# A change to a kernel

A Trainium2 kernel in raw Bass. Each change is traced through the code before it is run; then its result is given, and at the end why.

## The inputs

From the reference program:

~~~python
kernel_name = 'mk_macaron_d1_jaxref_r4_5dcc6d'
~~~

The reference program's inputs, by name, type and shape:

~~~text
L0_attn_x: float32 [2, 2048, 256]
L0_attn_Wq: float32 [256, 256]
L0_attn_bq: float32 [256]
L0_attn_Wk: float32 [256, 256]
L0_attn_bk: float32 [256]
L0_attn_Wv: float32 [256, 256]
L0_attn_bv: float32 [256]
L0_attn_Wo: float32 [256, 256]
L0_attn_bo: float32 [256]
L0_ffn_router_w: float32 [4, 256]
L0_ffn_rn_g: float32 [256]
L0_ffn_rn_b: float32 [256]
L0_ffn_w1: float32 [4, 256, 512]
L0_ffn_ln_g: float32 [4, 512]
L0_ffn_ln_b: float32 [4, 512]
L0_ffn_w2: float32 [4, 512, 256]
L0_ffn_on_g: float32 [256]
L0_ffn_on_b: float32 [256]
~~~

## The kernel

This version passes the check below. Parts that the changes do not touch are left out, as marked.

~~~python
from contextlib import ExitStack
import concourse.bass as bass
from concourse import mybir
ALU = mybir.AluOpType
ACT = mybir.ActivationFunctionType
AX = mybir.AxisListType
F32 = mybir.dt.float32
F16 = mybir.dt.float16
U32 = mybir.dt.uint32
I32 = mybir.dt.int32
RMAX = bass.bass_isa.ReduceOp.max
P = 128
# ... lines 13 to 17 left out
S_SHIFT = 2.0 ** -19
STD_SHIFT = 64.0
ROUND = 2.0 ** 23
def macaron_kernel(nc, x, Wq, bq, Wk, bk, Wv, bv, Wo, bo, router_w, rn_g, rn_b, w1, ln_g, ln_b, w2, on_g, on_b, out):
    NB, T, D = x.shape
    E, _, H = w1.shape
    NT = NB * T // P
    KC = D // P
    HC = H // P
    TB = 4
    BT = TB * P
# ... lines 29 to 35 stand in the diff
    TO = 8
    GO = GT // TO
    S2 = 2 * P
    NJ = GT + E - 1
    NP = 2 * NJ
    REG = GT * P + S2
    AHEAD = 5
    R_HS, R_HT, R_SD, R_Y, R_C = 3, 5, 5, 4, 3
    x_t = x.rearrange("b (n p) d -> p (b n) d", p=P)
    out_t = out.rearrange("b (n p) d -> p (b n) d", p=P)
    slots_in = [nc.dram_tensor(f"slots_in{b}", (E * REG, 2 * D), F16).ap() for b in range(2)]
    w2_kept = nc.dram_tensor("w2_kept", (P, 2 * HC * E * D), F16).ap()
    slots_out = [nc.dram_tensor(f"slots_out{b}", (NJ * S2, D), F32).ap() for b in range(2)]
    with ExitStack() as ctx:
        def sb(name, shape, dt=F32):
            return ctx.enter_context(nc.sbuf_tensor(name, shape, dt))
        def sem(name):
            return ctx.enter_context(nc.semaphore(name))
        bank = [ctx.enter_context(nc.psum_tensor(f"bank{i}", [P, 512], F32)) for i in range(8)]
        X = sb("X", [P, NT, D])
        w1h, w1l = ([[sb(f"w1{part}{c}{m}", [P, E, P], F16) for m in range(HC)] for c in range(KC)] for part in "hl")
        w2all = sb("w2all", [P, 2, HC, E, D], F16)
        w2h, w2l = ([w2all[:, part, k] for k in range(HC)] for part in range(2))
        gramh, graml = ([sb(f"gram{part}{c}", [P, E, D], F16) for c in range(KC)] for part in "hl")
        routw = sb("routw", [P, KC, 2 * E], F16)
# ... lines 61 to 63 left out
        identf = sb("identf", [P, P])
        ident16 = sb("ident16", [P, P], F16)
        upper16 = sb("upper16", [P, P], F16)
        ones16 = sb("ones16", [P, P], F16)
# ... lines 68 to 70 left out
        before = sb("before", [P, E, E])
        after = sb("after", [P, E, E])
        jrow = sb("jrow", [P, NJ])
        area = sb("area", [P, 101 * 256])
        def at_kb(kb, shape, dt=F32):
            n = 1
            for k in shape:
                n *= k
            words = n if dt == F32 else n // 2
            assert 256 * kb + words <= 101 * 256
            v = area[:, int(256 * kb):int(256 * kb) + words]
            v = v if dt == F32 else v.bitcast(dt)
            names = "abcdef"[:len(shape)]
            if len(shape) == 1:
                return v
            return v.rearrange(f"p ({' '.join(names)}) -> p {' '.join(names)}", **dict(zip(names, shape)))
# ... lines 87 to 113 left out
        acc1 = at_kb(91, [R_C, D])
        hTa2 = at_kb(94, [2, 2 * KC, P], F16)
# ... lines 116 to 135 stand in the diff
        rngc = sb("rngc", [P, KC])
        rnbc = sb("rnbc", [P, KC])
# ... lines 138 to 153 left out
        epsq, bscale, kappa, aev, iys, gscale = (sc[:, k:k + 1] for k in (0, 1, 2, 4, 5, 7))
        qc, q1, qr, q2, qa, sa = (q[:, k:k + 1] for k in range(6))
        wTh = sb("wTh", [P, 3, KC, D], F16)
        wTl = sb("wTl", [P, 3, KC, D], F16)
        woT = sb("woT", [P, KC, D])
# ... lines 159 to 165 stand in the diff
        xve = sb("xve", [P, GQ, TB])
        xrs = sb("xrs", [P, GQ, TB])
# ... lines 168 to 222 left out
        l_att = sem("l_att")
        l_w1 = [sem(f"l_w1_{e}") for e in range(E)]
        l_x = [sem(f"l_x{k}") for k in range(NBLK)]
# ... lines 226 to 244 left out
        (b_h2, b_U, b_var, b_ve, b_sd, b_s12, b_sdT, b_sdr, b_A, b_Rh, b_Rl, b_O, b_Y) = (
            sem("b_" + n) for n in (
                "h2", "gram_psum", "var", "var_guarded", "stds", "std_parts", "std_T_psum",
                "std_row", "hid_psum", "relu_high", "relu_low", "out_psum", "out_scaled"))
        (c_ya, c_acc, c_mv, c_rs, c_x) = (sem("c_" + n) for n in (
# ... lines 250 to 264 stand in the diff
        m_w2 = sem("w2_kept_and_back")
        dve_done = sem("dve_done")
        pool_done = sem("pool_done")
        block = ctx.enter_context(nc.Block())
        def wait(eng, s, value):
            if value > 0:
                eng.wait_ge(s, value)
# ... lines 272 to 335 left out
        def _(sp):
# ... lines 337 to 340 left out
            for e in range(E):
                sp.dma_start(w128[:, e], w1[e, P:P + 1].to_broadcast([P, H])).then_inc(l_w128, 16)
# ... lines 343 to 348 left out
            for d, v in ((ong, on_g), (onb, on_b)):
                sp.dma_start(d[:, :], v.rearrange("(a n) -> a n", a=1).to_broadcast([P, D])).then_inc(l_on, 16)
            for k in range(GQ, NBLK):
                load_x(k)
            for k, v in enumerate((bq, bk)):
                sp.dma_start(bqk[:, k, :], v.rearrange("(c p) -> p c", p=P),
                             allow_slow_non_contiguous=True).then_inc(l_att, 16)
            for d, v in ((bvB, bv), (boB, bo)):
                sp.dma_start(d[:, :], v.rearrange("(a n) -> a n", a=1).to_broadcast([P, D])).then_inc(l_att, 16)
            def pads(G):
# ... lines 359 to 362 left out
                for e in range(E):
                    row = sp.value_load(padp[0:1, G % 2, e:e + 1], min_val=0, max_val=(E - 1) * REG + GT * P)
                    sp.dma_start(slots_in[G % 2][bass.ds(row, S2), :].rearrange("(s p) d -> p s d", p=P),
                                 zrow[:, :].unsqueeze(1).to_broadcast([P, 2, 2 * D])).then_inc(sc_p[G % 2], 16)
# ... lines 367 to 383 left out
            def store_slots(p, k):
                G, J = group(p)
                S = 2 * p + k
                sp.wait_ge(b_Y, S + 1)
# ... lines 388 to 391 left out
            def mixture(f):
                p0, p1 = f * NP, (f + 1) * NP
                for p in range(p0, p0 + AHEAD):
# ... lines 395 to 402 stand in the diff
                else:
                    sp.wait_ge(m_w2, 16)
# ... lines 405 to 410 left out
                        load_slots(p + AHEAD)
                store_slots(p1 - 1, 0)
# ... lines 413 to 419 stand in the diff
                    sp.dma_start(qx[rows, c % 2, j], qp[rows, :, :, cols]).then_inc(a_qx[c % 2], 16)
            def turn_row(i):
# ... lines 422 to 425 left out
            def attention():
                sp.wait_ge(a_zero, 1)
                expand(0)
                expand(1)
                for c in range(NT):
# ... lines 431 to 437 left out
            for i in range(NT):
                sp.wait_ge(c_x, NT + i + 1)
                sp.dma_start(out_t[:, i, :], X[:, i, :]).then_inc(s_out, 16)
            sp.wait_ge(s_out, 16 * NT)
        @block.gpsimd
        def _(pool):
            step = Steps(pool, pool_done)
            step(pool.memset(identf[:, :], 0.0))
            step(pool.affine_select(out=identf[:, :], in_=identf[:, :], compare_op=ALU.not_equal, fill=1.0,
                                    base=0, pattern=[[-1, P]], channel_multiplier=1))
# ... lines 448 to 459 left out
            pool.tensor_copy(ident16[:, :], identf[:, :])
            step(pool.memset(upper16[:, :], 1.0))
            step(pool.affine_select(out=upper16[:, :], in_=upper16[:, :], compare_op=ALU.is_gt, fill=0.0,
                                    base=0, pattern=[[1, P]], channel_multiplier=-1))
            step(pool.memset(before[:, :, :], 1.0))
            step(pool.affine_select(out=before[:, :, :], in_=before[:, :, :], compare_op=ALU.is_ge, fill=0.0,
                                    base=-1, pattern=[[1, E], [-1, E]], channel_multiplier=0))
            step(pool.tensor_scalar(after[:, :, :], before[:, :, :], -1.0, 1.0, ALU.mult, ALU.add))
            pool.iota(regbase[:, :], pattern=[[REG, E]], base=0, channel_multiplier=0,
                      allow_small_or_imprecise_dtypes=True)
            pool.iota(jrow[:, :], pattern=[[1, NJ]], base=0, channel_multiplier=0,
# ... lines 471 to 478 stand in the diff
                                        base=base, pattern=[[jd, HPC], [0, HD]], channel_multiplier=cm))
# ... lines 480 to 482 left out
            def quad_again(Q):
                pool.wait_ge(r_v2, Q + 1)
                cols = slice(Q % GQ * TB, (Q % GQ + 1) * TB)
                pool.tensor_tensor(r2[:, cols], r2t[:, Q % GQ], nhalf[:, :], ALU.pow).then_inc(r_r2, 1)
# ... lines 487 to 499 left out
            def pair_std(p):
                pool.wait_ge(b_ve, p + 1)
                wait(pool, b_Y, 2 * (p - R_SD + 1))
                pool.tensor_tensor(stds[:, p % R_SD], vare[:, p % 2].unsqueeze(2).to_broadcast([P, 2, 2]),
                                   expo[:, :].unsqueeze(1).to_broadcast([P, 2, 2]), ALU.pow).then_inc(b_sd, 1)
# ... lines 505 to 568 left out
            def gather_last(t):
                if t == 0:
                    for r in range(R_Y):
                        pool.wait_ge(st_y[r], 16 * uses(4 * NP, r, R_Y))
                    pool.wait_ge(r_pos, 4)
                for k, d in enumerate((yA3, yB3)):
# ... lines 575 to 577 left out
            def last_rstd(k):
                pool.wait_ge(c_mv, 3 * GT + k + 1)
                ts = slice(TB * k, TB * (k + 1))
                pool.tensor_tensor(ars3[:, ts], ave3[:, ts], nhalf[:, :], ALU.pow).then_inc(c_rs, 1)
            def clear():
# ... lines 583 to 589 stand in the diff
                f = xf
                me, qe, mo, qo = (ost[:, :, k] for k in (1, 2, 4, 5))
                pool.tensor_tensor(f[:, 0], me, mo, ALU.add)
                pool.tensor_tensor(f[:, 1], me, mo, ALU.subtract)
# ... lines 594 to 603 left out
            def add_bias(n):
                wait(pool, s_h, n + 1)
                xt = X[:, n * TB:(n + 1) * TB, :]
                pool.tensor_tensor(xt, xt, boB[:, :].unsqueeze(1).to_broadcast([P, TB, D]),
                                   ALU.add).then_inc(a_xb, 1)
# ... lines 609 to 641 stand in the diff
                        quad_again(quad_in(c - 3))
# ... lines 643 to 652 left out
        def _(dve):
            step = Steps(dve, dve_done)
            def quad_norm(Q):
# ... lines 656 to 658 left out
                else:
                    dve.wait_ge(a_x, TB * (k + 1))
# ... lines 661 to 677 left out
            def row_low(i):
                dve.wait_ge(r_hh, i + 1)
                dve.tensor_tensor(rows_of(i)[:, 1], h_of(i), rows_of(i)[:, 0], ALU.subtract).then_inc(r_hl, 1)
            def logits(O):
# ... lines 682 to 691 left out
                dve.tensor_tensor(lgd[:, :, :], lgc[:, :, :], lmax[:, :].unsqueeze(2).to_broadcast([P, TO, E]),
                                  ALU.subtract).then_inc(r_lgd, 1)
# ... lines 694 to 1090 left out
            def hT_low(n):
                for c in range(KC):
                    wait(dve, s_hTh, KC * n + (c + 1))
# ... lines 1094 to 1100 stand in the diff
                last.then_inc(p_mx, 1)
            def attention_scales():
# ... lines 1103 to 1114 left out
                dve.tensor_scalar(iys, sc[:, 6:7], qi[:, 5:6], 1.0 / S_SHIFT, ALU.mult, ALU.mult)
                dve.tensor_scalar(bqk[:, :, :], bqk[:, :, :], sa, None, ALU.mult)
                dve.tensor_scalar(bvB[:, :], bvB[:, :], sa, None, ALU.mult).then_inc(p_q, 1)
            def weight_low(k):
                dve.wait_ge(a_wh, k + 1)
                dve.scalar_tensor_tensor(out=wTl[:, k].rearrange("p c n -> p (c n)"), in0=bank[6 + k % 2][:, :],
                                         scalar=qa, in1=wTh[:, k].rearrange("p c n -> p (c n)"),
                                         op0=ALU.mult, op1=ALU.subtract).then_inc(a_wl, 1)
            def query_low(n):
# ... lines 1124 to 1130 stand in the diff
                    rows = slice(2 * j, 2 * j + 2)
                    dve.tensor_tensor(ktok[:, n % 2, 1, rows].rearrange("p t d -> p (t d)"), bank[6 + j][:, :],
                                      ktok[:, n % 2, 0, rows].rearrange("p t d -> p (t d)"),
                                      ALU.subtract).then_inc(a_ktl, 1)
            def values(n):
                wait(dve, a_kt, 2 * n + 2)
                wait(dve, a_kl, n + 1)
                for j in range(2):
                    wait(dve, a_v, 2 * n + (j + 1))
                    dve.scalar_tensor_tensor(out=vf[:, 2 * j:2 * j + 2],
                                             in0=bank[6 + j][:, :].rearrange("p (t d) -> p t d", t=2), scalar=aev,
                                             in1=bvB[:, :].unsqueeze(1).to_broadcast([P, 2, D]),
                                             op0=ALU.mult, op1=ALU.add).then_inc(a_vf, 1)
# ... lines 1144 to 1187 stand in the diff
                        wait(dve, a_wo, c)
                        if octet_in(c, 0) is not None:
                            logits(octet_in(c, 0))
                        if octet_in(c, 2) is not None:
# ... lines 1192 to 1207 stand in the diff
                        token_out(leaving(c - 3))
                    if leaving(c - 1) is not None:
# ... lines 1210 to 1218 left out
                    if c == LOGITS_IN[-1] + 2:
                        tables(2)
# ... lines 1221 to 1226 stand in the diff
            mixture(0)
            attention()
            mixture(1)
        @block.scalar
        def _(act):
# ... lines 1232 to 1236 left out
            act.dma_start(gamB[:, :, :].rearrange("p e n -> p (e n)"),
                          ln_g.rearrange("(a e) n -> a (e n)", a=1).to_broadcast([P, E * H])).then_inc(l_gam, 16)
            def row(i):
# ... lines 1240 to 1243 left out
                act.activation(h_of(i), X[:, i % NT, :], ACT.Identity,
                               bias=xnr[:, b, k:k + 1], scale=xrs[:, b, k:k + 1])
                if i % TO == 0 and G >= 1:
                    act.wait_ge(sc_h[i // TO % GO], 32 * TO * G)
                if i == 2 * GT:
                    act.wait_ge(m_w2, 16)
                    act.wait_ge(b_O, 2 * NP)
                act.activation(rows_of(i)[:, 0], X[:, i % NT, :], ACT.Identity,
                               bias=xnr[:, b, k:k + 1], scale=xrs[:, b, k:k + 1]).then_inc(r_hh, 1)
            def row_T(i):
                act.wait_ge(r_T, turned(i) + 1)
                wait(act, r_L, i - 3)
                act.activation(hTa[:, i % 4].rearrange("p c t -> p (c t)"), token_bank(i)[:, 0:D].bitcast(F16),
                               ACT.Copy).then_inc(r_hT, 1)
# ... lines 1258 to 1261 left out
            def std_row(p):
                act.wait_ge(b_sdT, p + 1)
                act.activation(hT[0:1, p % R_HT, 1::2, :],
                               bank[4][0:1, D:2 * D].bitcast(F16).rearrange("p (k t) -> p k t", k=2),
                               ACT.Copy).then_inc(b_sdr, 1)
# ... lines 1267 to 1271 left out
            def scale_out(p, k):
# ... lines 1273 to 1276 left out
                act.activation(ysb[:, S % R_Y], bank[2 + k][:, 0:D], ACT.Copy,
                               scale=stds[:, p % R_SD, k, 1:2]).then_inc(b_Y, 1)
            def first_weighted(i):
# ... lines 1280 to 1284 left out
                act.activation(acc[:, r], yA[:, r], ACT.Copy,
                               scale=gate[:, G % 2, 0, i % GT:i % GT + 1]).then_inc(c_ya, 1)
# ... lines 1287 to 1296 left out
            def weights():
                def centre(e):
                    act.wait_ge(p_m, e + 1)
                    for c in range(KC):
                        act.activation(w1r[:, e, c, :], w1r[:, e, c, :], ACT.Identity,
                                       bias=nmean[:, e * KC + c:e * KC + c + 1]).then_inc(p_c, 1)
# ... lines 1303 to 1309 left out
                def gram_high(e):
                    act.wait_ge(p_g, e + 1)
                    for c in range(KC):
                        last = act.activation(gramh[c][:, e, :], bank[4 + e % 2][:, c * D:(c + 1) * D], ACT.Copy,
                                              scale=gscale)
# ... lines 1315 to 1396 left out
                if second and j in (16, 17):
                    h_rows(1, range(2 * (j - 16), 2 * (j - 15)))
# ... lines 1399 to 1405 stand in the diff
                    wait(act, s_rs, n + 1)
                    wait(act, s_T, KC * n)
                for t in tiles:
                    last = act.activation(h[:, t, :], X[:, n * TB + t, :], ACT.Identity,
                                          bias=onr[:, t:t + 1], scale=ors[:, t:t + 1])
                if tiles[-1] == TB - 1:
                    last.then_inc(s_h, 1)
            def hT_high(n):
                for c in range(KC):
                    wait(act, s_T, KC * n + (c + 1))
                    if c == 0:
                        wait(act, a_v, 2 * n)
                    act.activation(hTh[:, c, :], bank[6 + c][:, :], ACT.Copy).then_inc(s_hTh, 1)
            def weight_high(k):
                act.wait_ge(a_w, k + 1)
                act.wait_ge(p_q, 3)
                src = bank[6 + k % 2][:, :]
                if k < 3:
                    act.activation(wTh[:, k].rearrange("p c n -> p (c n)"), src, ACT.Copy, scale=qa).then_inc(a_wh, 1)
                else:
                    act.activation(woT[:, :, :].rearrange("p c n -> p (c n)"), src, ACT.Copy).then_inc(a_wh, 1)
            def qk_copy(n, k, dst):
                if k == 1:
# ... lines 1429 to 1441 stand in the diff
            def ktok_high(n):
                for j in range(2):
                    wait(act, a_kt, 2 * n + (j + 1))
                    act.activation(ktok[:, n % 2, 0, 2 * j:2 * j + 2].rearrange("p t d -> p (t d)"),
                                   bank[6 + j][:, :], ACT.Copy).then_inc(a_kth, 1)
# ... lines 1447 to 1467 stand in the diff
                act.wait_ge(c_x, GT)
# ... lines 1469 to 1476 stand in the diff
                    if c > 0:
                        yT_copy(c - 1)
                    if t == 0 and next_block:
                        hT_high(n + 1)
                    if t == 3 and n + 2 < NBLK:
                        h_rows(n + 2, range(2, TB))
# ... lines 1483 to 1490 stand in the diff
                    if leaving(c - 1) is not None:
                        first_weighted(leaving(c - 1))
                    if row_in(c) is not None:
                        row(row_in(c))
# ... lines 1495 to 1504 stand in the diff
                yT_copy(NT - 1)
# ... lines 1506 to 1509 left out
        def _(pe):
# ... lines 1511 to 1530 left out
            def maxima_T(k):
# ... lines 1532 to 1538 left out
                pe.transpose(max_bank(k)[0:4, 0:P], mx[:, k, :], identf[:, :]).then_inc(p_mt, 1)
# ... lines 1540 to 1553 left out
            def router(i):
# ... lines 1555 to 1566 left out
                for c in range(KC):
                    pe.matmul(o, a[:, c], routw[:, c, 0:E], start=(first and c == 0), stop=False, skip_group_check=True)
                    pe.matmul(o, a[:, c], routw[:, c, E:2 * E], start=False, stop=False, skip_group_check=True)
                    last = pe.matmul(o, a[:, KC + c], routw[:, c, 0:E], start=False, stop=(c == KC - 1),
                                     skip_group_check=True)
# ... lines 1572 to 1661 left out
            def layer2(p, s, e):
# ... lines 1663 to 1669 left out
                rows = slice(s * P, (s + 1) * P)
# ... lines 1671 to 1731 left out
            def rows_out_T(n):
                wait(pe, s_h, n + 1)
                wait(pe, a_vf, 2 * n)
# ... lines 1735 to 1738 left out
            def weight_T(k):
                if k == 0:
                    pe.wait_ge(p_q, 3)
                if k >= 2:
                    pe.wait_ge(a_wl, k - 1)
# ... lines 1744 to 1747 left out
                last.then_inc(a_w, 1)
            def split_product(o, lhs, rhs, start, stop, **kw):
                (lh, ll), (rh, rl) = lhs, rhs
                pe.matmul(o, lh, rh, start=start, stop=False, **kw)
                pe.matmul(o, lh, rl, start=False, stop=False, **kw)
                return pe.matmul(o, ll, rh, start=False, stop=stop, **kw)
            def projected(n, k):
                for m in range(KC):
                    if k == 1:
                        wait(pe, s_hTl, KC * n + KC)
                    else:
                        wait(pe, a_qf, 4 * n + (m + 1))
                    cols = slice(m * P, (m + 1) * P)
# ... lines 1761 to 1765 left out
                    last.then_inc(a_qk, 1)
            def keys_T(n):
                wait(pe, a_qf, 4 * n + 4)
                for j in range(2):
                    for t in range(2 * j, 2 * j + 2):
                        for m in range(KC):
                            last = pe.transpose(bank[6 + j][:, (t % 2) * D + m * P:(t % 2) * D + (m + 1) * P],
                                                kf[:, m, t * P:(t + 1) * P], identf[:, :])
                    last.then_inc(a_kt, 1)
            def values(n):
                for j in range(2):
                    wait(pe, a_ktl, 2 * n + (j + 1))
                    for t in range(2 * j, 2 * j + 2):
                        rows = slice(t * P, (t + 1) * P)
                        for c in range(KC):
                            last = split_product(bank[6 + j][:, (t % 2) * D:(t % 2 + 1) * D],
                                                 (hTh[:, c, rows], hTl[:, c, rows]),
# ... lines 1783 to 1840 stand in the diff
                    router(row_in(c + 1 - 3))
                for m in range(KC):
                    last = pe.matmul(bank[5][:, 0:D], yT[:, m, :], woT[:, m, :], start=(m == 0), stop=(m == KC - 1))
                last.then_inc(a_wo, 1)
            def attention():
# ... lines 1846 to 1867 stand in the diff
                        projected(n + 1, 0)
                    if t == 2 and n + 1 < NBLK:
                        values(n + 1)
                    if t == 3 and n + 2 < NBLK:
                        rows_out_T(n + 2)
                y_T(NT - 1)
                project(NT - 1)
# ... lines 1875 to 1898 left out
~~~

## The check

Each version is built for the chip and then run in the instruction-level simulator with its race detector on. The run must end, and the outputs must be finite and agree with the reference within bounds. A version can fail by a data race, a semaphore race, a deadlock, NaN or inf, wrong values, a read of memory that it has not written, or a refusal by the build. The simulator fills memory that was never written with NaN and refuses most reads of bytes that still belong to an earlier tile.

## Change 1, to the kernel above

~~~diff
--- before.py
+++ after.py
@@ -29,7 +29,7 @@
     NBLK = NT // TB
     HD = 16
     HPC = P // HD
-    NG = D // HD // 4
+    CH = P // 2
     NX = 16 * HPC
     GT = 16
     GQ = GT // TB
@@ -116,20 +116,19 @@
         h1 = at_kb(96, [2, D])
         hrow2 = w2all[:, :, :, :, :].rearrange("p a k e d -> p (a k e d)").rearrange("p (t c d) -> p t c d", c=2, d=D)
         wqkv = at_kb(72, [4, KC, D])
-        sm = at_kb(0, [NG, 4, P])
-        shl = at_kb(8, [2, 2, NG, 4, P], F16)
+        sm = at_kb(0, [KC, HPC, CH])
+        shl = at_kb(8, [2, 2, KC, HPC, CH], F16)
+        zst = at_kb(16, [2, 2, KC, P])
         ktok = at_kb(24, [2, 2, TB, D], F16)
         vtok = at_kb(32, [2, 2, TB, D], F16)
         qx = at_kb(40, [2, HPC, KC, 2, P], F16)
-        qf = at_kb(56, [2, KC, BT])
+        qf = [[at_kb(kb, [2 * TB, 2, CH]) for kb in kbs] for kbs in ((56, 60), (4, 20))]
         kf = at_kb(64, [KC, BT])
         vf = at_kb(64, [TB, D])
         qp = at_kb(68, [KC, 2, BT], F16)
         kp = at_kb(72, [2, KC, 2, BT], F16)
-        ysb_a = at_kb(80, [D])
+        ysb_a = at_kb(80, [2, P])
         yT = at_kb(81, [KC, P])
-        dz = at_kb(82, [KC, P])
-        zst = at_kb(83, [2, KC, P])
         rw = sb("rw", [E, D])
         rwT = sb("rwT", [P, KC, E])
         rwg = sb("rwg", [P, KC, E])
@@ -159,7 +158,7 @@
         bqk = sb("bqk", [P, 2, KC])
         bvB = sb("bvB", [P, D])
         boB = sb("boB", [P, D])
-        causal = sb("causal", [P, P])
+        causal = sb("causal", [P, CH])
         sameh = sb("sameh", [P, P])
         xst = sb("xst", [P, GQ, TB, 6])
         xmv = sb("xmv", [P, GQ, TB, 2])
@@ -250,15 +249,13 @@
             "first_weighted", "summed", "stats", "rstd", "x_updated"))
         (s_mv, s_rs, s_h, s_T, s_hTh, s_hTl) = (sem("o_" + n) for n in (
             "stats", "rstd", "rows", "rows_T_psum", "rows_T_high", "rows_T_low"))
-        (a_zero, a_mask, a_w, a_wh, a_wl, a_qk, a_qf, a_qh, a_kh, a_qp, a_kl, a_kt, a_kth, a_ktl, a_v, a_vf,
-         a_vh, a_vl, a_xb, a_s, a_sm, a_sh, a_sl, a_sll, a_y, a_ysb, a_yt, a_ytc, a_wo, a_x, a_dz, a_dzm, a_z) = (
+        (a_zero, a_w, a_wh, a_wl, a_qk, a_qf, a_qh, a_kh, a_qp, a_kl, a_kt, a_kth, a_ktl, a_v, a_vf,
+         a_vh, a_vl, a_xb, a_s, a_sm, a_sh, a_sl, a_y, a_ysb, a_yt, a_ytc, a_wo, a_x, a_dz, a_z) = (
             sem("a_" + n) for n in (
-            "queries_cleared", "state_cleared", "weights_T_psum", "weights_high", "weights_low", "qk_psum", "qk_copied",
+            "queries_cleared", "weights_T_psum", "weights_high", "weights_low", "qk_psum", "qk_copied",
             "q_high", "k_high", "q_parts", "k_parts", "ktok_psum", "ktok_high", "ktok_low", "v_psum",
             "v_copied", "v_high", "v_low", "bias_added", "scores_psum", "scores_masked", "scores_high", "scores_low",
-            "last_scores_low",
-            "y_psum", "y_copied", "yT_psum", "yT_copied", "proj_psum", "x_updated", "kv_psum", "kv_masked",
-            "kv_added"))
+            "y_psum", "y_copied", "yT_psum", "yT_copied", "proj_psum", "x_updated", "kv_psum", "states"))
         a_qx = [sem(f"a_q_expanded{b}") for b in range(2)]
         g_y3 = [sem(f"gathered_last{k}") for k in range(GQ)]
         l_tT = [sem(f"rows_T_{b}") for b in range(2)]
@@ -395,8 +392,13 @@
                     load_slots(p)
                 w2flat = w2all[:, :, :, :, :].rearrange("p a k e d -> p (a k e d)")
                 if f == 0:
-                    for k, w in enumerate((Wq, Wk, Wv, Wo)):
+                    for k, w in enumerate((Wq, Wk, Wv)):
                         sp.dma_start(wqkv[:, k], w.rearrange("(c p) n -> p c n", p=P)).then_inc(l_att, 16)
+                    for c in range(KC):
+                        for r in range(2):
+                            sp.dma_start(wqkv[:, 3, c, r * P:(r + 1) * P].rearrange("p (x d) -> p x d", d=HD),
+                                         Wo[c * P:(c + 1) * P].rearrange("p (x r d) -> r p x d", r=2, d=HD)[r]
+                                         ).then_inc(l_att, 16)
                     sp.wait_ge(p_w2h, HC)
                     sp.wait_ge(p_w2l, HC)
                     sp.dma_start(w2_kept, w2flat).then_inc(m_w2, 16)
@@ -413,7 +415,7 @@
                 store_slots(p1 - 1, 1)
             def expand(c):
                 wait(sp, a_qp, c // TB + 1)
-                wait(sp, a_s, NG * (c - 1))
+                wait(sp, a_s, KC * (c - 1))
                 cols = slice(c % TB * P, (c % TB + 1) * P)
                 for j in range(HPC):
                     rows = slice(j * HD, (j + 1) * HD)
@@ -471,8 +473,10 @@
                       allow_small_or_imprecise_dtypes=True).then_inc(p_k, 1)
             pool.memset(causal[:, :], 1.0)
             step(pool.memset(sameh[:, :], 1.0))
-            step(pool.affine_select(out=causal[:, :], in_=causal[:, :], compare_op=ALU.is_ge, fill=0.0,
-                                    base=0, pattern=[[1, P]], channel_multiplier=-1))
+            for r in range(2):
+                rows = slice(r * CH, (r + 1) * CH)
+                step(pool.affine_select(out=causal[rows, :], in_=causal[rows, :], compare_op=ALU.is_ge, fill=0.0,
+                                        base=0, pattern=[[1, CH]], channel_multiplier=-1))
             sameh_v = sameh[:, :].rearrange("p (j d) -> p j d", d=HD)
             for base, jd, cm in ((0, -HD, 1), (HD - 1, HD, -1)):
                 step(pool.affine_select(out=sameh_v, in_=sameh_v, compare_op=ALU.is_ge, fill=0.0,
@@ -583,7 +587,6 @@
                 pool.wait_ge(p_w1l, KC * HC)
                 pool.wait_ge(r_L, 2 * GT)
                 pool.memset(qx.rearrange("p b a c d t -> p (b a c d t)").bitcast(F32), 0.0).then_inc(a_zero, 1)
-                pool.memset(zst, 0.0).then_inc(a_mask, 1)
             def rs(n):
                 wait(pool, s_mv, n + 1)
                 wait(pool, s_h, n)
@@ -609,33 +612,26 @@
             def key_low(n):
                 wait(pool, a_kh, n + 1)
                 pool.tensor_tensor(kp[:, n % 2, :, 1], kf, kp[:, n % 2, :, 0], ALU.subtract).then_inc(a_kl, 1)
-            def score_low(c, g):
-                wait(pool, a_sh, NG * c + (g + 1))
+            def score_low(c, m):
+                wait(pool, a_sh, KC * c + (m + 1))
                 wait(pool, a_y, c - 1)
-                pool.tensor_tensor(shl[:, c % 2, 1, g], sm[:, g], shl[:, c % 2, 0, g], ALU.subtract).then_inc(a_sl, 1)
-            def add_state(c):
-                b = c // (NT // 2)
-                wait(pool, a_dzm, c + 1)
-                wait(pool, a_y, c + 1)
-                pool.tensor_tensor(zst[:, b], zst[:, b], dz, ALU.add).then_inc(a_z, 1)
+                pool.tensor_tensor(shl[:, c % 2, 1, m], sm[:, m], shl[:, c % 2, 0, m], ALU.subtract).then_inc(a_sl, 1)
             def attention():
-                pool.wait_ge(a_mask, 1)
                 add_bias(0)
                 key_low(0)
-                for g in range(NG - 1):
-                    score_low(0, g)
+                for m in range(KC):
+                    score_low(0, m)
                 for c in range(NT):
                     n, t = c // TB, c % TB
                     if t == 1 and n + 2 < NBLK:
                         rs(n + 2)
-                    for g in range(NG - 1):
+                    for m in range(KC):
                         if c + 1 < NT:
-                            score_low(c + 1, g)
-                        if t == 1 and g == 0 and n + 1 < NBLK:
+                            score_low(c + 1, m)
+                        if t == 1 and m == 0 and n + 1 < NBLK:
                             key_low(n + 1)
                     if t == 0 and n + 1 < NBLK:
                         add_bias(n + 1)
-                    add_state(c)
                     if quad_in(c - 1) is not None:
                         quad_rstd(quad_in(c - 1))
                     if quad_in(c - 3) is not None:
@@ -1094,7 +1090,7 @@
                     dve.tensor_tensor(hTl[:, c, :], bank[6 + c][:, :], hTh[:, c, :],
                                       ALU.subtract).then_inc(s_hTl, 1)
             def attention_maxima():
-                dve.wait_ge(l_att, 16 * 8)
+                dve.wait_ge(l_att, 16 * 11)
                 for j, a in enumerate((wqkv[:, 0:3].rearrange("p k c n -> p (k c n)"),
                                        bqk[:, :, :].rearrange("p k c -> p (k c)"), bvB[:, :])):
                     last = dve.tensor_reduce(mx[:, 3, j:j + 1], a, AX.X, ALU.max, apply_absolute_value=True)
@@ -1124,7 +1120,10 @@
                 wait(dve, a_qh, n + 1)
                 for b in range(2):
                     wait(dve, a_qx[b], NX * 2 * n)
-                dve.tensor_tensor(qp[:, :, 1], qf[:, n % 2], qp[:, :, 0], ALU.subtract).then_inc(a_qp, 1)
+                for c in range(KC):
+                    high, low = (qp[:, c, b].rearrange("p (a t) -> p a t", t=CH) for b in range(2))
+                    last = dve.tensor_tensor(low, qf[n % 2][c][:, :, 0], high, ALU.subtract)
+                last.then_inc(a_qp, 1)
             def ktok_low(n):
                 for j in range(2):
                     wait(dve, a_kth, 2 * n + (j + 1))
@@ -1144,44 +1143,39 @@
             def value_low(n):
                 wait(dve, a_vh, n + 1)
                 dve.tensor_tensor(vtok[:, n % 2, 1], vf, vtok[:, n % 2, 0], ALU.subtract).then_inc(a_vl, 1)
-            def mask_scores(c, g):
-                wait(dve, a_s, NG * c + (g + 1))
-                if g < NG - 1:
-                    wait(dve, a_sl, (NG - 1) * (c - 1) + (g + 1))
-                else:
-                    wait(dve, a_sll, c)
-                dve.scalar_tensor_tensor(out=sm[:, g], in0=bank[g][:, :].rearrange("p (j t) -> p j t", j=4),
-                                         scalar=S_SHIFT, in1=causal[:, :].unsqueeze(1).to_broadcast([P, 4, P]),
+            def mask_scores(c, m):
+                wait(dve, a_s, KC * c + (m + 1))
+                wait(dve, a_sl, KC * (c - 1) + (m + 1))
+                dve.scalar_tensor_tensor(out=sm[:, m], in0=bank[m][:, :].rearrange("p (j t) -> p j t", t=CH),
+                                         scalar=S_SHIFT, in1=causal[:, :].unsqueeze(1).to_broadcast([P, HPC, CH]),
                                          op0=ALU.mult, op1=ALU.mult).then_inc(a_sm, 1)
-            def last_score_low(c):
-                wait(dve, a_sh, NG * c + NG)
-                wait(dve, a_y, c - 1)
-                dve.tensor_tensor(shl[:, c % 2, 1, NG - 1], sm[:, NG - 1], shl[:, c % 2, 0, NG - 1],
-                                  ALU.subtract).then_inc(a_sll, 1)
             def update_x(c):
                 wait(dve, a_wo, c + 1)
                 dve.wait_ge(a_xb, c // TB + 1)
                 dve.tensor_tensor(X[:, c, :], bank[5][:, 0:D], X[:, c, :], ALU.add).then_inc(a_x, 1)
-            def mask_kv(c):
-                wait(dve, a_dz, c + 1)
-                wait(dve, a_z, c)
-                dve.scalar_tensor_tensor(out=dz, in0=bank[5][:, 0:D].rearrange("p (c v) -> p c v", c=KC),
+            def state(c, half):
+                wait(dve, a_y, c - 1)
+                if half == 0 and c % GT == 0:
+                    dve.memset(zst[:, c % 2, 0], 0.0).then_inc(a_z, 1)
+                    return
+                dve.wait_ge(a_dz, 2 * c + half)
+                dve.scalar_tensor_tensor(out=zst[:, c % 2, half], in0=bank[2][:, 0:D].rearrange("p (c v) -> p c v", c=KC),
                                          scalar=S_SHIFT, in1=sameh[:, :].unsqueeze(1).to_broadcast([P, KC, P]),
-                                         op0=ALU.mult, op1=ALU.mult).then_inc(a_dzm, 1)
+                                         op0=ALU.mult, op1=ALU.mult).then_inc(a_z, 1)
             def attention():
                 query_low(0)
                 ktok_low(0)
                 values(0)
                 value_low(0)
-                for g in range(NG):
-                    mask_scores(0, g)
-                last_score_low(0)
+                state(0, 0)
+                state(0, 1)
+                for m in range(KC):
+                    mask_scores(0, m)
                 for c in range(NT):
                     n, t = c // TB, c % TB
                     more, next_block = c + 1 < NT, n + 1 < NBLK
                     if more:
                         mask_scores(c + 1, 0)
-                        mask_scores(c + 1, 1)
                     if t == 0 and next_block:
                         hT_low(n + 1)
                     if c > 0:
@@ -1192,16 +1186,13 @@
                             place(octet_in(c, 2))
                         update_x(c - 1)
                     if more:
-                        mask_scores(c + 1, 2)
-                        mask_scores(c + 1, 3)
+                        mask_scores(c + 1, 1)
+                        state(c + 1, 0)
                     if t == 2 and next_block:
                         query_low(n + 1)
                         ktok_low(n + 1)
                     if t == 3 and next_block:
                         value_low(n + 1)
-                    if more:
-                        last_score_low(c + 1)
-                    mask_kv(c)
                     if t == 0 and n + 2 < NBLK:
                         x_stats(n + 2)
                     if leaving(c - 3) is not None:
@@ -1221,6 +1212,8 @@
                     if c == LOGITS_IN[-1] + 4:
                         positions(2)
                         gates(2)
+                    if more:
+                        state(c + 1, 1)
                     if t == 2 and next_block:
                         values(n + 1)
                 update_x(NT - 1)
@@ -1399,7 +1392,7 @@
             def keys_ahead():
                 for o in range(GO):
                     act.wait_ge(sc_h[o], 32 * TO * 2)
-                qk_copy(0, 1, kf)
+                qk_copy(0, 1, [kf[:, c] for c in range(KC)])
                 key_high(0)
             def h_rows(n, tiles):
                 if tiles[0] == 0:
@@ -1429,13 +1422,18 @@
                     wait(act, a_vl, n)
                 for c in range(KC):
                     wait(act, a_qk, 4 * n + (2 * (1 - k) + c + 1))
-                    act.activation(dst[:, c], bank[6 + c][:, :], ACT.Identity, bias=bqk[:, k, c:c + 1],
-                                   scale=aev).then_inc(a_qf, 1)
+                    src = bank[6 + c][:, :]
+                    if k == 0:
+                        src = src.rearrange("p (a t) -> p a t", t=CH).unsqueeze(2).to_broadcast([P, 2 * TB, 2, CH])
+                    act.activation(dst[c], src, ACT.Identity, bias=bqk[:, k, c:c + 1], scale=aev).then_inc(a_qf, 1)
             def query_high(n):
                 for b in range(2):
                     wait(act, a_qx[b], NX * 2 * n)
                 wait(act, a_qf, 4 * n + 4)
-                act.activation(qp[:, :, 0], qf[:, n % 2], ACT.Copy).then_inc(a_qh, 1)
+                for c in range(KC):
+                    last = act.activation(qp[:, c, 0].rearrange("p (a t) -> p a t", t=CH), qf[n % 2][c][:, :, 0],
+                                          ACT.Copy)
+                last.then_inc(a_qh, 1)
             def key_high(n):
                 wait(act, a_qf, 4 * n + 2)
                 act.activation(kp[:, n % 2, :, 0], kf, ACT.Copy).then_inc(a_kh, 1)
@@ -1447,21 +1445,26 @@
             def value_high(n):
                 wait(act, a_vf, 2 * n + 2)
                 act.activation(vtok[:, n % 2, 0], vf, ACT.Copy).then_inc(a_vh, 1)
-            def score_high(c, g):
-                wait(act, a_sm, NG * c + (g + 1))
+            def score_high(c, m):
+                wait(act, a_sm, KC * c + (m + 1))
                 wait(act, a_y, c - 1)
-                act.activation(shl[:, c % 2, 0, g], sm[:, g], ACT.Copy).then_inc(a_sh, 1)
+                act.activation(shl[:, c % 2, 0, m], sm[:, m], ACT.Copy).then_inc(a_sh, 1)
             def y_copy(c):
                 wait(act, a_y, c + 1)
                 wait(act, a_yt, c)
-                act.activation(ysb_a, bank[4][:, 0:D], ACT.Copy, scale=iys).then_inc(a_ysb, 1)
+                y = bank[4][:, :].rearrange("p (x r d) -> p x r d", r=2, d=HD)
+                ys = ysb_a.rearrange("p a (x d) -> p (a x) d", d=HD)
+                for r in range(2):
+                    rows = slice(r * CH, (r + 1) * CH)
+                    last = act.activation(ys[rows], y[rows, :, r], ACT.Copy, scale=iys[rows])
+                last.then_inc(a_ysb, 1)
             def yT_copy(c):
                 wait(act, a_yt, c + 1)
                 wait(act, a_wo, c)
-                act.activation(yT, bank[4][:, 0:D].rearrange("p (c t) -> p c t", c=KC),
-                               ACT.Copy).then_inc(a_ytc, 1)
+                act.activation(yT.rearrange("p r (a t) -> p r a t", a=2),
+                               bank[4][:, 0:D].rearrange("p (a r t) -> p r a t", a=2, r=2), ACT.Copy).then_inc(a_ytc, 1)
             def attention():
-                qk_copy(0, 0, qf[:, 0])
+                qk_copy(0, 0, qf[0])
                 query_high(0)
                 ktok_high(0)
                 value_high(0)
@@ -1469,8 +1472,8 @@
                 act.wait_ge(b_var, 2 * NP)
                 for r in range(R_Y):
                     act.wait_ge(st_y[r], 16 * uses(2 * NP, r, R_Y))
-                for g in range(NG):
-                    score_high(0, g)
+                for m in range(KC):
+                    score_high(0, m)
                 for c in range(NT):
                     n, t = c // TB, c % TB
                     next_block = n + 1 < NBLK
@@ -1483,8 +1486,8 @@
                     if t == 3 and next_block:
                         value_high(n + 1)
                     if c + 1 < NT:
-                        for g in range(NG):
-                            score_high(c + 1, g)
+                        for m in range(KC):
+                            score_high(c + 1, m)
                     if t == 2 and next_block:
                         ktok_high(n + 1)
                     y_copy(c)
@@ -1495,10 +1498,10 @@
                     if octet_in(c, 0) is not None:
                         exps(octet_in(c, 0))
                     if t == 0 and next_block:
-                        qk_copy(n + 1, 1, kf)
+                        qk_copy(n + 1, 1, [kf[:, c] for c in range(KC)])
                         key_high(n + 1)
                     if t == 1 and next_block:
-                        qk_copy(n + 1, 0, qf[:, (n + 1) % 2])
+                        qk_copy(n + 1, 0, qf[(n + 1) % 2])
                         query_high(n + 1)
                     if t == 2 and n + 2 < NBLK:
                         h_rows(n + 2, range(0, 2))
@@ -1783,58 +1786,66 @@
                                                  (wTh[:, 2, c, :], wTl[:, 2, c, :]),
                                                  c == 0, c == KC - 1)
                     last.then_inc(a_v, 1)
-            def scores(c, g):
+            def scores(c, m):
                 n, t = c // TB, c % TB
-                if g == 0:
+                if m == 0:
                     if t == 0:
                         wait(pe, a_kl, n + 1)
                     wait(pe, a_qx[c % 2], NX * (c // 2 + 1))
-                wait(pe, a_sm, NG * (c - 1) + (g + 1))
-                m, j0 = g // 2, 4 * (g % 2)
-                cols = slice(t * P, (t + 1) * P)
-                split_product(bank[g][:, :].rearrange("p (j t) -> p j t", j=4),
-                              (kp[:, n % 2, m, 0, cols], kp[:, n % 2, m, 1, cols]),
-                              (qx[:, c % 2, j0:j0 + 4, m, 0, :], qx[:, c % 2, j0:j0 + 4, m, 1, :]),
-                              True, True).then_inc(a_s, 1)
+                wait(pe, a_sm, KC * (c - 1) + (m + 1))
+                for half in range(2):
+                    rows = slice(half * CH, (half + 1) * CH)
+                    cols = slice(t * P + half * CH, t * P + (half + 1) * CH)
+                    last = split_product(bank[m][rows, :].rearrange("p (j t) -> p j t", t=CH),
+                                         (kp[:, n % 2, m, 0, cols], kp[:, n % 2, m, 1, cols]),
+                                         (qx[:, c % 2, :, m, 0, rows], qx[:, c % 2, :, m, 1, rows]),
+                                         True, True)
+                last.then_inc(a_s, 1)
             def outputs(c):
                 n, t = c // TB, c % TB
-                par, b = n % 2, c // (NT // 2)
-                wait(pe, a_z, c)
+                par = n % 2
+                wait(pe, a_z, 2 * c + 2)
                 wait(pe, a_ytc, c)
-                if c == 0:
-                    pe.wait_ge(a_mask, 1)
-                cols = slice(t * P, (t + 1) * P)
-                for m in range(KC):
-                    pe.matmul(bank[4][:, m * P:(m + 1) * P], qf[:, par, m, cols], zst[:, b, m, :],
-                              start=(m == 0), stop=False, skip_group_check=True)
-                wait(pe, a_sl, (NG - 1) * c + (NG - 1))
-                wait(pe, a_sll, c + 1)
+                for half in range(2):
+                    for m in range(KC):
+                        pe.matmul(bank[4][:, half * D + m * P:half * D + (m + 1) * P],
+                                  qf[par][m][:, 2 * t + half].rearrange("p a t -> p (a t)"), zst[:, c % 2, half, m, :],
+                                  start=(half == 0 and m == 0), stop=False, skip_group_check=True)
+                wait(pe, a_sl, KC * (c + 1))
                 if t == 0:
                     wait(pe, a_vl, n + 1)
-                for hd in range(4 * NG):
-                    vs = slice(hd * HD, (hd + 1) * HD)
-                    g, j = hd // 4, hd % 4
-                    last = split_product(bank[4][:, vs], (shl[:, c % 2, 0, g, j], shl[:, c % 2, 1, g, j]),
-                                         (vtok[:, par, 0, t, vs], vtok[:, par, 1, t, vs]),
-                                         False, hd == 4 * NG - 1, skip_group_check=True)
+                for half in range(2):
+                    rows = slice(half * CH, (half + 1) * CH)
+                    for hd in range(0, KC * HPC, 2):
+                        m, j = hd // HPC, hd % HPC
+                        vs = slice(hd * HD, (hd + 2) * HD)
+                        last = split_product(bank[4][:, half * D + hd * HD:half * D + (hd + 2) * HD],
+                                             (shl[rows, c % 2, 0, m, j:j + 2], shl[rows, c % 2, 1, m, j:j + 2]),
+                                             (vtok[rows, par, 0, t, vs], vtok[rows, par, 1, t, vs]),
+                                             False, half == 1 and hd == KC * HPC - 2, skip_group_check=True)
                 last.then_inc(a_y, 1)
-            def keys_values(c):
+            def keys_values(c, half):
                 t, par = c % TB, c // TB % 2
-                wait(pe, a_x, c)
+                if c == 0 and half == 0:
+                    pe.wait_ge(b_Y, 2 * NP)
+                if t == 0 and half == 0:
+                    wait(pe, a_vl, c // TB + 1)
+                wait(pe, a_z, 2 * c + half + 1)
+                rows = slice(half * CH, (half + 1) * CH)
                 for m in range(KC):
                     cols = slice(m * P, (m + 1) * P)
-                    last = split_product(bank[5][:, cols], (ktok[:, par, 0, t, cols], ktok[:, par, 1, t, cols]),
-                                         (vtok[:, par, 0, t, cols], vtok[:, par, 1, t, cols]),
-                                         True, True)
+                    last = split_product(bank[2][:, cols], (ktok[rows, par, 0, t, cols], ktok[rows, par, 1, t, cols]),
+                                         (vtok[rows, par, 0, t, cols], vtok[rows, par, 1, t, cols]),
+                                         c % GT == 0 and half == 0 and m == 0, True, skip_group_check=True)
                 last.then_inc(a_dz, 1)
             def y_T(c):
                 wait(pe, a_ysb, c + 1)
                 for m in range(KC):
-                    last = pe.transpose(bank[4][:, m * P:(m + 1) * P], ysb_a[:, m * P:(m + 1) * P], identf[:, :])
+                    last = pe.transpose(bank[4][:, m * P:(m + 1) * P], ysb_a[:, m, :], identf[:, :])
                 last.then_inc(a_yt, 1)
             def project(c):
                 wait(pe, a_ytc, c + 1)
-                wait(pe, a_dzm, c + 1)
+                wait(pe, a_x, c)
                 if octet_in(c + 1, 2) is not None:
                     prefix(octet_in(c + 1, 2))
                 if row_in(c + 1 - 3) is not None:
@@ -1846,22 +1857,27 @@
                 projected(0, 0)
                 keys_T(0)
                 values(0)
-                for g in range(NG):
-                    scores(0, g)
+                for m in range(KC):
+                    scores(0, m)
+                keys_values(0, 0)
                 rows_out_T(1)
                 for c in range(NT):
                     n, t = c // TB, c % TB
-                    for g in range(NG):
-                        if c + 1 < NT:
-                            scores(c + 1, g)
-                        if g == 0 and c > 0:
-                            y_T(c - 1)
-                        if g == 1 and c > 0:
-                            project(c - 1)
+                    if c + 1 < NT:
+                        scores(c + 1, 0)
+                    if c > 0:
+                        y_T(c - 1)
+                    if c + 1 < NT:
+                        scores(c + 1, 1)
+                    if c > 0:
+                        project(c - 1)
+                    if c + 1 < NT:
+                        keys_values(c, 1)
                     if t == 2 and n + 1 < NBLK:
                         keys_T(n + 1)
                     outputs(c)
-                    keys_values(c)
+                    if c + 1 < NT:
+                        keys_values(c + 1, 0)
                     if t == 0 and n + 1 < NBLK:
                         projected(n + 1, 1)
                     if t == 1 and n + 1 < NBLK:
~~~

### Trace

1. The diff in order.
- `NG` goes and `CH` = 64 arrives.
- Area map: `sm`, `shl` shrink; `zst` moves from 83 to 16 KB; `qf` becomes four pieces at 56, 60, 4, 20 KB; `ysb_a` is `[2, P]`; `dz` goes.
- `causal` is `[P, 64]`, masked in two partition halves.
- Semaphores `a_mask`, `a_sll`, `a_dzm` go; `a_z` becomes "states".
- SP: `Wo` is loaded with permuted columns in four DMAs; `expand` counts by KC.
- Pool: no zst clear, no `add_state`; `score_low` runs for both m.
- DVE: `query_low` split, `mask_scores` by m, `last_score_low` and `mask_kv` removed, `state` added (bank 2).
- ACT: `qk_copy` duplicates queries, `y_copy` picks diagonals, `yT_copy` permutes.
- PE: scores in banks 0 and 1, output over all 512 columns of bank 4, state in bank 2, projection in bank 5.

2. Area map with D=256, KC=2, HPC=8. `sm`: 1024 words, 0–4 KB. `qf[1][0]`: 8·2·64 words, 4–8. `shl`: 4096 halves, 8–16. `zst`: 1024 words, 16–20. `qf[1][1]`: 20–24. `ktok` 24–32, `vtok` 32–40, `qx` 40–56, `qf[0]` 56–64, `kf`/`vf` 64–68, `qp` 68–72, `kp` 72–80, `ysb_a` 80–81, `yT` 81–82. No new overlap inside attention.

3. Does the early DVE memset of `zst` hit live bytes of mixture 0? `state(0, 0)` follows `value_low(0)`, hence `a_vh` (ACT has passed its mixture), and `a_v` (PE has too). ACT's `st_y` waits come after `value_high(0)`, so DMA reads of the mixture's `ysb` are not ordered before it. Whether `ysb` lies at 16–20 KB stands in lines left out. This stays open.

4. `l_att`: previously 4+2+2 = 8 DMAs; now 3+4+2+2 = 11, and the printed wait is `16 * 11`. The permuted column `r*128 + x*16 + d` takes feature `x*32 + r*16 + d`. Source and destination are both `[128, 8, 16]`, with d contiguous.

5. Scores: `bank[m][rows, :]` with 64 key columns as stationary and `[P, 8, 64]` moving gives 64 x 512, one bank. Both halves use start. The Trainium skill's PSUM page confines the clear to the written quadrants, so half 1 (64–127) does not clear half 0. `a_s` rises 2 per tile; `mask_scores` waits 2c+m+1, and PE reuses the bank after `a_sm` 2(c-1)+m+1. `expand(c)` waits `a_s` 2(c-1), so `scores(c-2)` is finished with that `qx`.

6. Causal mask: each half has local query t and local key s. `affine_select` on `rows` 64–127 uses base 0, right if the channel index is counted from the slice's first partition. The Trainium skill does not say; this is a residual risk.

7. State counts. DVE order is (0,0)=1, (0,1)=2, (1,0)=3 on `a_z`; PE order is (0,0)=1, (0,1)=2, (1,0)=3 on `a_dz`. `state(0, 1)` waits `a_dz` 1; `state(1, 0)` waits 2. `keys_values(c, half)` waits `a_z` 2c+half+1, so bank 2 is read before it is added to. At c=16, `state(16, 0)` writes zeros and returns with `a_z` = 33; `keys_values(16, 0)` uses start and waits 33. DVE order puts the bank read by `state(15, 1)` before that. Last: `state(31, 1)` waits `a_dz` 63 = 2·31+1, issued at c=30. `outputs(31)` waits `a_z` 64.

8. Does the running bank keep its sum? Start is set only for m=0 on the first half of the sequence, with M=128, clearing the whole bank; m=1 then overwrites where its bits are clear. Later matmuls have no start and add. The skill's PSUM page allows a synchronised mid-group read. First use: `pe.wait_ge(b_Y, 2 * NP)` guards bank 2 against `scale_out`.

9. `zst[:, c % 2]` is read by `outputs(c-2)`; `state(c, …)` waits `a_y` c-1, which covers it.

10. Cycle check, middle trip c=5. PE: scores(6,0), y_T(4), scores(6,1), project(4), keys_values(5,1), outputs(5), keys_values(6,0). DVE: mask(6,0), update_x(4), mask(6,1), state(6,0), …, state(6,1). `keys_values(5, 1)` needs `a_z` 12 from state(5,1) of trip 4. `state(6, 0)` needs `a_dz` 12, issued before outputs(5). `outputs(5)` needs `a_sl` 12, written in trip 4. ACT's score_high(6) needs mask(6,1), before any DVE wait on outputs(5). At t=3, keys_values(c+1,0) needs `a_vl` n+2; `value_low(n+1)` precedes state(c+1,1), and its input values were issued at t=2. At t=2 `ktok_low` depends on `keys_T`, ahead of outputs(c). No cycle.

11. `outputs`: duplicated queries `[2, 64]` give M=128; the first start clears bank 4 and the other three quarter-blocks overwrite. Then `shl[rows, …, j:j+2]` puts head j on partitions 0–63 and j+1 on 64–127, against 32 value columns. `y_copy` takes r-th 16 columns on r-th 64 partitions, the correct diagonals. The stationary operand here is `[64, 2, 64]`, contiguous but not flattened; whether the builder objects is not shown.

12. Row tiles: the two halves contract partitions 0–63 and 64–127, writing bank 4 back to back with no wait. The skill's PSUM page warns that different row tiles must not write one bank at once, and that a collision raises an error on the chip. The half-0 and half-1 columns differ, but the bank and quadrants match. On silicon this is a real hazard. The instructions sit in one in-order PE queue, with MATMULs starting and completing in program order; whether the simulator's detector models row-tile overlap is not shown. In `keys_values` the halves are separated by `a_z`.

13. `ysb_a[r*64+t, half, pair*16+d]` transposes to columns half·128 + r·64 + t; `yT_copy` reorders to `[r, half, t]`. Chunk r of `woT` then has rows pair·16+d, matching step 4. Bank 4 reuse: y_T waits `a_ysb`, outputs waits `a_ytc`.

14. Bank 5: `project(c)` waits `a_x` c, and the DVE `logits` and `place` calls sit before `update_x(c-1)`. This replaces the removed `a_dzm` ordering.

15. `qf[par]` pieces: written at t=1 of the block before, after `a_qk` from PE, which is behind the previous block's outputs. `query_high`, `query_low` read copy 0, `[P, 8, 64]`, matching `qp` split by 64. The broadcast source `[P, 8, 2, 64]` matches the destination.

16. No fault follows from printed lines in the algebra, counts or order. Open risks: the row-tile pair in bank 4, the early `zst` memset, the half-partition mask. The riskiest new access is the DVE read of the accumulating bank 2, closed by `wait(pe, a_z, 2 * c + half + 1)`. A pass is forecast; failing that, a race.

Verdict before the run: it passes the check (chance of passing: 70 in 100).

### Result

The version failed with a data race.

~~~text
PsumBankConflict: PSUM bank conflict (core 0): PE WRITE(bank4) and the earlier PE WRITE(bank4) both use PSUM bank 4, partitions 0-31, and nothing orders them: the earlier instruction is PE instruction #2864 and engine PE is only synchronized with PE instructions through #2810. PSUM collision: two Tensor Engine matmuls from different row tiles (stationary operands at SBUF partitions 0 and 64, tiling mode 64x128) write the same PSUM bank quadrant (partitions 0-127 and 0-127) without ordering. The PE array runs different row tiles of one tiling mode concurrently; on trn2 this is NRT error 1004 (PSUM_COLLISION) at 4 or more fp32 columns per matmul and silently wrong sums at 1-2 columns.
Prior Instruction I-18861 :  PE Matmult out=[dt.float32@bank4_set+224:[[512, 128], [1, 32]]] in=[dt.float16@area_set+16608:[[51712, 64], [1, 32]], dt.float16@area_set+6016:[[51712, 64], [1, 128]]] start_tensor_calc=False stop_tensor_calc=False tile_size=(64, 128) tile_position=(0, 0) 
Current Instruction I-18862 :  PE Matmult out=[dt.float32@bank4_set+256:[[512, 128], [1, 32]]] in=[dt.float16@area_set+3325952:[[51712, 64], [1, 32]], dt.float16@area_set+3313664:[[51712, 64], [1, 128]]] start_tensor_calc=False stop_tensor_calc=False tile_size=(64, 128) tile_position=(64, 0) 
~~~

## Trying a fix

Step 12 found it: in `outputs(0)`, I-18861 (columns 224–255) and I-18862 (256–287) need a completion wait between them. Its claim for `keys_values` fails at c=16: `state(16, 0)` returns before waiting on `a_dz`, so bank 2's `keys_values(15, 1)` needs `a_dz` 32.

~~~diff
--- before.py
+++ after.py
@@ -261,4 +261,5 @@
         l_tT = [sem(f"rows_T_{b}") for b in range(2)]
         m_w2 = sem("w2_kept_and_back")
+        a_y0 = sem("a_y_first_half")
         dve_done = sem("dve_done")
         pool_done = sem("pool_done")
@@ -1817,4 +1818,7 @@
                 for half in range(2):
                     rows = slice(half * CH, (half + 1) * CH)
+                    if half == 1:
+                        last.then_inc(a_y0, 1)
+                        pe.wait_ge(a_y0, c + 1)
                     for hd in range(0, KC * HPC, 2):
                         m, j = hd // HPC, hd % HPC
@@ -1832,4 +1836,5 @@
                     wait(pe, a_vl, c // TB + 1)
                 wait(pe, a_z, 2 * c + half + 1)
+                wait(pe, a_dz, 2 * c + half)
                 rows = slice(half * CH, (half + 1) * CH)
                 for m in range(KC):
~~~

The last half-0 matmul now signals its completion, and PE waits for count `c + 1` before half 1 writes bank 4. `keys_values(c, half)` waits for exactly the `2 * c + half` earlier increments of `a_dz`, all ahead of it in PE order, so neither wait can deadlock. One semaphore is added where the change dropped three. The remaining risk is a fault hidden so far, such as left-out code using bank 4's upper columns. A pass is likelier than not. Chance of passing: 75 in 100.

The patched version passed the check.

The run confirms the `a_y0` wait between the halves of `outputs`, on the simulator; the patched version was not run on a chip. The patch cures the fault and gives up any overlap of the two halves. The wait for `a_dz` 32 belongs to `keys_values(16, 0)`; `keys_values(15, 1)`, which the try names, is what raises the count to 32. No run tested the `a_dz` wait in `keys_values` alone. It closes the c=16 gap, but elsewhere `a_z` already implies it, and with matmuls completing in order the `a_y0` wait in `outputs(15)` also covers that pair.

## Why change 1 failed

The rule that decides is on the Trainium skill's PSUM page: different row tiles may not write one bank at the same time, and software must order them. The page measures the collision for one bank and quadrant, and both halves write all four quadrants of bank 4, so disjoint columns do not help. A chip is expected to report an error, since the page measures error 1004 at four or more fp32 columns and these matmuls write 32.

Before the change these matmuls contracted all 128 partitions, so there were no row tiles to order. The same rule applies to bank 2 at c=16.

The trace in hindsight. Step 12 found the exact pair, then let it go: "whether the simulator's detector models row-tile overlap is not shown". It set program order against the hazard. But in-order start and completion still allows overlap, as the skill's TensorE page shows for row tiles started about 4 ns apart, and the PSUM page lists this very case as an error. With `rows` of 64, one `bank[4]` and no wait, that should have decided the forecast.

Step 12's "In `keys_values` the halves are separated by `a_z`" holds for the two halves of one `c`, but it is false between `keys_values(15, 1)` and `keys_values(16, 0)`. At c=16 the early `return` in `state(16, 0)` skips `dve.wait_ge(a_dz, 2 * c + half)`, so `a_z` can reach 33 before `a_dz` reaches 32. Step 7 passed over this too. The patched version puts `wait(pe, a_dz, 2 * c + half)` in `keys_values`. Whether the checker would have reported this pair is not run.

Step 16's "No fault follows from printed lines in the algebra, counts or order" is false as well: both unordered pairs can be read from printed lines.

To carry over. When a matmul's contraction is split into partition halves, check that different row tiles of one tiling mode write different PSUM banks, or that a semaphore wait that covers the earlier one's completion, or an explicit drain, stands between any two that write one bank and quadrant; PE program order and disjoint columns do not suffice. Follow that wait through early returns such as a sequence reset.
